# A change to a kernel

A Trainium2 kernel in raw Bass. Each change is traced through the code before it is run; then its result is given, and at the end why.

## The inputs

From the reference program:

~~~python
kernel_name = 'mk_gnn_resnorm_d2_gnn_r32_6052f0'
~~~

The reference program's inputs, by name, type and shape:

~~~text
x: float32 [3125, 128]
src: int32 [103125]
dst: int32 [103125]
edge_attr_20: float32 [103125, 20]
edge_weight: float32 [103125]
L0_gnn_W_in: float32 [128, 128]
L0_gnn_b_in: float32 [128]
L0_gnn_Wf1: float32 [20, 128]
L0_gnn_bf1: float32 [128]
L0_gnn_Wf2: float32 [128, 128]
L0_gnn_bf2: float32 [128]
L0_gnn_Wo1: float32 [128, 128]
L0_gnn_bo1: float32 [128]
L0_gnn_Wo2: float32 [128, 128]
L0_gnn_bo2: float32 [128]
L1_gnn_W1_w: float32 [128, 128]
L1_gnn_W1_b: float32 [128]
L1_gnn_W2_w: float32 [128, 128]
L1_gnn_W2_b: float32 [128]
L1_gnn_Watt_w: float32 [128, 128]
L1_gnn_Watt_b: float32 [128]
L1_gnn_a: float32 [256, 1]
~~~

## The kernel

This version passes the check below. Parts that the changes do not touch are left out, as marked.

~~~python
import math
from contextlib import ExitStack
import concourse.bass as bass
from concourse import mybir
F32 = mybir.dt.float32
BF16 = mybir.dt.bfloat16
I32 = mybir.dt.int32
I16 = mybir.dt.int16
U8 = mybir.dt.uint8
ALU = mybir.AluOpType
ACT = mybir.ActivationFunctionType
AX = mybir.AxisListType.X
P = 128
N, D = 3125, 128
NB = -(-N // P)
NP = NB * P
CB = 5
NC = NB // CB
CN = CB * P
Q = 126
QN = NB * Q
CQ = CB * Q
# ... lines 23 to 29 left out
TQ = HALF // P
TG = WG // P
PAD_DST = 4095
MR = D + 2
W = 6
KT = 3
NK = QN // W
# ... lines 37 to 43 left out
YARD = 17536
# ... lines 45 to 49 left out
HG = 5
HB = NB // HG
WN = 42
NWIN = -(-NP // WN)
RW = D + 1
# ... lines 55 to 70 left out
XR = 4
# ... lines 72 to 84 left out
CR = 4
EARLY = 2
TWICE = 8
def build(nc, a, out):
    ctx = ExitStack()
    with ctx:
        def sb(name, shape, dt=F32):
            return ctx.enter_context(nc.sbuf_tensor(name, shape, dt))
        def sem(name):
            return ctx.enter_context(nc.semaphore(name))
# ... lines 95 to 110 left out
        ps_d = ctx.enter_context(nc.psum_tensor("ps_d", [P, 2, 512], F32))
# ... lines 112 to 130 left out
        w1x = sb("w1x", [P, MR])
# ... lines 132 to 139 left out
        b1x = sb("b1x", [1, MR])
        b2 = sb("b2", [P, 1])
        c2row = sb("c2row", [1, D])
        cf_row = sb("cf_row", [1, D])
        cf_left = sb("cf_left", [1, D])
        cf_split = sb("cf_split", [1, 3, TQ, D], BF16)
        cf3 = sb("cf3", [P, TQ * D], BF16)
        wa2b = sb("wa2b", [P, P])
        agg_t = sb("agg_t", [P, NP])
        last_bases = sb("last_bases", [1, NB], I32)
        last_away = sb("last_away", [P, NB, KS[NS - 1] + 1])
        added = sems("added", XR)
        def scattered(r, halves):
            return 16 * sum(min(TQ, REAL - k * TQ) for k in range(r, halves, XR))
        def all_added(eng, halves):
            for r in range(XR):
                eng.wait_ge(added[r], scattered(r, halves))
        yard = sb("yard", [P, YARD])
        LK = KS[NS - 1]
        LATE_TILES = NB * LK + CB
        LATE_AT = [w * LK + max(0, w - (NB - CB)) for w in range(NB + 1)]
        LATE_K = [KF[NS - 1][w] for w in range(NB)]
        CHUNK_K = [LATE_K[c * CB] for c in range(NC)]
# ... lines 163 to 168 stand in the diff
            return eng.dma_start(late[:, LATE_AT[w]:LATE_AT[w] + LATE_K[w], :],
                                 table[NS - 1][bass.ds(base, LATE_K[w] * P), :].rearrange("(k p) d -> p k d", p=P)
                                 ).then_inc(late_in[w // CB], 16)
        edges = ctx.enter_context(ExitStack())
        def held(name, shape, dt=F32):
            return edges.enter_context(nc.sbuf_tensor(name, shape, dt))
        win_i = held("win_i", [P, NWIN], I32)
        win_off = held("win_off", [P, NWIN])
        src_col = held("src_col", [P, NT], I32)
        lo_f = held("lo_f", [P, NT])
        pos = held("pos", [P, NT], I32)
        bases = held("bases", [1, NS * NB], I32)
        bases_f = held("bases_f", [1, NS * NB])
        tot_row = held("tot_row", [1, NS * NB])
        tot_all = held("tot_all", [P, NS * NB])
        rounds = held("rounds", [1, 1], I32)
        passes = held("passes", [1, 1], I32)
        slot = held("slot", [P, NS, KM])
        away = held("away", [P, NS, NB, KM])
        w_col = held("w_col", [P, NT])
# ... lines 189 to 200 left out
        def window(first, w):
            start = nc.s_assert_within((first + w * WN) * 3, 0, (NP - WN) * 3, skip_runtime_bounds_check_because=(
                "base_row is at most NP - WN * (number of windows)"))
            return bass.ds(start, 3 * WN)
        def off_slots():
            for s in range(NS):
                k = KS[s] + 1
                ins = nc.vector.tensor_tensor(away[:, s, :, 0:k], slot[:, s, 0:k].unsqueeze(1).to_broadcast([P, NB, k]),
                                              tot_all[:, s * NB:(s + 1) * NB].unsqueeze(2).to_broadcast([P, NB, k]),
# ... lines 210 to 222 left out
        def plots(first):
            at = [first]
            def plot(shape, dt=F32, size=4):
                rows, count = shape[0], math.prod(shape[1:])
                words = -(-count * size // 4)
                flat = yard[0:rows, at[0]:at[0] + words]
                at[0] += words
                assert at[0] <= YARD
                if dt is not F32:
                    flat = flat.bitcast(dt)[:, 0:count]
                if len(shape) == 2:
                    return flat
                names = "abc"[0:len(shape) - 1]
                return flat.rearrange(f"p ({' '.join(names)}) -> p {' '.join(names)}",
                                      **{n: k for n, k in zip(names, shape[1:])})
            return plot, at
        plot, after = plots(0)
        win1 = plot([P, NB, NT], BF16, 2)
        tri_bf = plot([P, P], BF16, 2)
        sel = plot([R2, NB], BF16, 2)
        first_2 = plot([R2, NT], BF16, 2)
        early, _ = plots(after[0])
        dst_in_rows = early([NG, WG], I32)
        own = plot([P, NB, P])
        lo_i = plot([P, NT], I32)
        share = plot([1, NS * NB])
        slot_i = plot([P, KM], I32)
        round_i = plot([1, RMAX], I32)
        round_n = plot([1, RMAX])
        share_top = plot([1, 1])
# ... lines 253 to 258 stand in the diff
        blk_key = plot([P, NK])
        tid = plot([P, SC])
        iota_two = plot([P, (P + KW) // 2])
        iota_lo = iota_two.bitcast(BF16)[:, 0:P]
        iota_key = iota_two.bitcast(BF16)[:, P:P + KW]
        tile_of = plot([P, NK, KT], I16, 2)
        shared = after[0]
        plot, after = plots(shared)
        dst7 = plot([P, SC, P], I32)
        src7 = plot([P, SC, P], I32)
        work_i = plot([P, 3, SC * P], I32).rearrange("p u (c n) -> p u c n", c=SC)
        dst7_f = plot([P, SC, P])
        sixth = plot([P, SC, P])
        block6 = plot([P, SC, P])
        in6 = plot([P, SC, P])
        high = plot([P, SC])
        low = plot([P, SC])
        high_col = plot([P, SC])
        low_col = plot([P, SC])
        blk_first = plot([P, NK])
# ... lines 279 to 285 left out
        plot, _ = plots(shared)
        under = plot([P, 2 * SC, NK], BF16, 2).rearrange("p (u c) n -> p u c n", u=2)
        plot, _ = plots(shared + 5 * SC * P)
# ... lines 289 to 292 left out
        plot, after = plots(shared)
        key2 = plot([P, NPAIR, 2], BF16, 2)
        lo2 = plot([P, NPAIR, 2], BF16, 2)
        paired = after[0]
        pick = plot([P, SC, NPAIR], BF16, 2)
        plot, _ = plots(paired)
# ... lines 299 to 331 left out
        def own_product(b, k, bank):
# ... lines 333 to 336 left out
            for w in range(w0, w0 + nw):
                mm = nc.tensor.matmul(bank[:, (w - w0) * n:(w - w0 + 1) * n], sel[:, w:w + 1].to_broadcast([R2, P]), first_2[:, t0:t0 + n],
# ... lines 339 to 351 left out
        with ExitStack() as prep:
            def tmp(name, shape, dt=F32):
                return prep.enter_context(nc.sbuf_tensor(name, shape, dt))
# ... lines 355 to 373 left out
            RK_PREP = 17
# ... lines 375 to 378 left out
            x_in = sem("x_in")
# ... lines 380 to 397 left out
            rk = sem("rk")
# ... lines 399 to 409 left out
            def _(sp):
                sp.dma_start(w_in[:], a["L0_gnn_W_in"]).then_inc(x_in, 16)
                sp.dma_start(b_in_b[:], a["L0_gnn_b_in"].partition_broadcast(P)).then_inc(x_in, 16)
                sp.dma_start(x_t[:], a["x_t"]).then_inc(x_in, 16)
# ... lines 414 to 446 left out
                firsts = [value(sp, ctrl[0:1, i:i + 1], NP - WN) for i in range(2)]
                sp.wait_ge(wrote, 16 * (NS + NC - 1))
                sp.wait_ge(h_end_out, 16)
                for i in range(2):
                    sp.dma_start(h_win[:, i, :], h_rows[window(firsts[i], 0), :]).then_inc(win_in[i], 16)
# ... lines 452 to 461 left out
            def _(act):
# ... lines 463 to 471 left out
                def split_cf(k):
                    act.wait_ge(small, 14 + k)
                    left = (cf_row, cf_left, cf_left)[k]
                    nc.scalar.activation(cf_split[:, k, :, :], left[:].unsqueeze(1).to_broadcast([1, TQ, D]),
                                         ACT.Copy).then_inc(cf_ready, 1)
                def high_h(c):
                    act.wait_ge(h_here, c + 1)
                    nc.scalar.activation(h3(c)[:, :, 0:D], h_sum[:, c % 2, :, :],
                                         ACT.Copy).then_inc(h_hi, 1)
                def middle_h(c):
                    act.wait_ge(h_rest, c + 1)
                    nc.scalar.activation(h3(c)[:, :, D:2 * D], h_left[:, c % 2, :, :],
                                         ACT.Copy).then_inc(h_mid, 1)
                nc.scalar.preload_act_table_set("natural_log_exp_and_others")
                act.wait_ge(small, 1)
                nc.scalar.activation(agg_t[:], ones[:, 0:1].to_broadcast([P, NP]), ACT.Copy, scale=0.0).then_inc(agg_zero, 1)
# ... lines 488 to 502 left out
            def _(pool):
# ... lines 504 to 534 left out
                pool.wait_ge(rk, 3)
# ... lines 536 to 541 left out
            def _(pe):
# ... lines 543 to 554 left out
                pe.wait_ge(rk, 3)
# ... lines 556 to 567 left out
                pe.wait_ge(x_in, 48)
                h_chunk(0)
                pe.wait_ge(rk, 4)
# ... lines 571 to 577 left out
                pe.wait_ge(rk, 6)
# ... lines 579 to 596 left out
                pe.wait_ge(rk, 7)
# ... lines 598 to 607 left out
                pe.wait_ge(rk, 11)
# ... lines 609 to 612 left out
                pe.wait_ge(rk, 12)
# ... lines 614 to 616 left out
            def _(dve):
# ... lines 618 to 623 left out
                def rank_link(ins):
                    ranked[0] += 1
                    ins.then_inc(rk, 1)
                    dve.wait_ge(rk, ranked[0])
                def rows_h(c):
# ... lines 629 to 632 left out
                    nc.vector.tensor_tensor(h_sum[:, c % 2, :, :], h_bank(c).rearrange("p (b d) -> p b d", d=D),
                                            b_in_b[:].unsqueeze(1).to_broadcast([P, CB, D]), ALU.add).then_inc(h_here, 1)
# ... lines 635 to 684 left out
                assert done[0] == 4
# ... lines 686 to 697 left out
                assert ranked[0] == 4
# ... lines 699 to 711 left out
                assert done[0] == 12
# ... lines 713 to 721 left out
                assert ranked[0] == 6
# ... lines 723 to 726 left out
                assert done[0] == 13
# ... lines 728 to 730 left out
                assert ranked[0] == 7
                first_sums(0, RB[1])
                first_parts(0, RB[1])
                assert ranked[0] == 11
# ... lines 735 to 738 left out
                assert done[0] == 14
                nc.vector.tensor_copy(w1x[:, MR - 1:MR], s[:, 256:257])
                nc.vector.tensor_copy(b1x[:, D:D + 1], ones_row[:, 0:1])
                nc.vector.tensor_copy(b1x[:, MR - 1:MR], s[0:1, 260:261])
# ... lines 743 to 749 left out
                assert done[0] == 16
# ... lines 751 to 753 left out
                assert done[0] == 17
# ... lines 755 to 760 left out
                assert ranked[0] == 12
# ... lines 762 to 768 left out
                assert ranked[0] == RK_PREP
        steps = ctx.enter_context(ExitStack())
        ended = sem("ended")
        with ExitStack() as conv:
            def tmp(name, shape, dt=F32):
                return conv.enter_context(nc.sbuf_tensor(name, shape, dt))
# ... lines 775 to 777 left out
            x_rows = tmp("x_rows", [P, XR, TQ, RW])
# ... lines 779 to 790 left out
            assert P + NK + SC + KW + MAXP <= QT_LATE * P
# ... lines 792 to 880 left out
            def acc(first, count=1):
                return ps_d[:, 0, first * P:(first + count) * P]
# ... lines 883 to 889 left out
            RK_ALL = RK_PREP + 8
# ... lines 891 to 910 left out
            def cells(j, first):
                return stage[:, j, :, first:first + GB * W].rearrange("p h (b d) -> p b h d", d=W)
# ... lines 913 to 931 left out
            def keys(b):
                t0, t1 = BANKS[b]
                n = t1 - t0
                return nc.vector.tensor_tensor(
                    key2[:, t0 * TP:t1 * TP, :].rearrange("p (b k) u -> p b k u", k=KT),
                    ps_d[:, 0, 0:n * TP].rearrange("p (b k) -> p b k", k=KT).unsqueeze(3).to_broadcast(
                        [P, n * NKT, KT, 2]),
                    blk_key[:, t0 * NKT:t1 * NKT].unsqueeze(2).unsqueeze(3).to_broadcast([P, n * NKT, KT, 2]),
                    ALU.subtract)
            def los(b):
                t0, t1 = BANKS[b]
                n = (t1 - t0) * TP
                return nc.scalar.activation(lo2[:, t0 * TP:t1 * TP, :],
                                            ps_d[:, 1, 0:n].unsqueeze(2).to_broadcast([P, n, 2]), ACT.Copy)
            def one_hots(buf, pair, lo_numbers, key_numbers):
                at = pair if isinstance(pair, slice) else bass.ds(pair, GP)
                nc.vector.tensor_tensor(
                    oh_lo[:, buf, :, :].rearrange("p g (n u) -> p g n u", u=2),
                    lo2[:, at, :].unsqueeze(2).to_broadcast([P, GP, P // 2, 2]),
                    lo_numbers.rearrange("p (n u) -> p n u", u=2).unsqueeze(1).to_broadcast([P, GP, P // 2, 2]),
                    ALU.is_equal)
                return nc.vector.tensor_tensor(
                    oh_key[:, buf, :, :].rearrange("p g (n u) -> p g n u", u=2),
                    key2[:, at, :].unsqueeze(2).to_broadcast([P, GP, KW // 2, 2]),
                    key_numbers.rearrange("p (n u) -> p n u", u=2).unsqueeze(1).to_broadcast([P, GP, KW // 2, 2]),
# ... lines 957 to 973 left out
            def _(sp):
                n_win = value(sp, ctrl[0:1, NG:NG + 1], NWIN, 1)
                def load_window(i):
                    first = value(sp, ctrl[0:1, i:i + 1], NP - WN)
                    sp.dma_start(h_win[:, i % 2, :], h_rows[window(first, 0), :]).then_inc(win_in[i % 2], 16)
# ... lines 979 to 1019 left out
                def more_windows():
# ... lines 1021 to 1027 left out
                    with sp.Fori(0, NG) as i:
# ... lines 1029 to 1033 left out
                        first = value(sp, ctrl[0:1, bass.ds(i, 1)], NP - WN)
                        with sp.Fori(0, n_win) as w:
                            sp.wait_ge(win_used, i * n_win + w + 1)
                            sp.dma_start(h_win[:, 0, :], h_rows[window(first, w), :]).then_inc(g_win, 16)
# ... lines 1038 to 1044 left out
                def more_rounds(count, first):
                    with sp.Fori(0, count) as r:
                        sp.wait_ge(m_set, r * 2 + 2)
                        stand_alone(sp)
                        whole_round(r * (NS * NB) + first)
                with sp.If(n_win < 2):
                    one_window(range(MID // 2))
                with sp.If(n_win > 1):
# ... lines 1053 to 1055 left out
                    sp.wait_ge(rk, RK_ALL)
# ... lines 1057 to 1060 left out
                with sp.If(n_win < 2):
                    sp.wait_ge(rk, RK_ALL)
                    n_round = value(sp, rounds[0:1, 0:1], RMAX + 1, 1)
                    one_window(range(MID // 2, NG))
                    rest_of_window()
                    with sp.If(n_round > 1):
                        sp.wait_ge(back_out, len(SETS))
                        all_added(sp, NH)
                        more_rounds(n_round - 1, 0)
                for j in range(2):
                    sp.wait_ge(c_out[j], (NB + 1 - j) // 2 * 32)
                with sp.If(n_pass > 1):
                    with sp.Fori(1, n_pass) as k:
                        sp.wait_ge(l_key, k * len(BANKS))
                        stand_alone(sp)
                        with sp.Fori(0, NB) as t:
                            at = k * NB + t
                            sp.dma_start(stage[:, 0:1, :, :], c_tab[bass.ds(t, 1)].rearrange("a p h n -> p a h n")).then_inc(l_in, 16)
                            sp.wait_ge(l_add, at * TGR + (1 - NB) * TGR)
                            sp.dma_start(c_tab[bass.ds(t, 1)].rearrange("a p h n -> p a h n"),
                                         stage[:, 0:1, :, :]).then_inc(l_out, 16)
                            sp.wait_ge(l_mask, at + 1 - NB)
                            sp.dma_start(m_tab[bass.ds(t, 1)].rearrange("a p h n -> p a h n"),
# ... lines 1084 to 1095 stand in the diff
                def hidden(j, rows):
                    return nc.tensor.matmul(ps_v[:, j, :], wf1[:], rows, start=True, stop=True)
                def bias(j):
                    nc.tensor.matmul(ps_wh[:, j, 0, :], ones3[:], cf3[:], start=True, stop=False, skip_group_check=True)
                def gather(j, bank, rows, first_window):
                    for q in range(TQ):
                        mm = nc.tensor.matmul(ps_wh[:, bank, 1, q * D:(q + 1) * D], onehot_t[:, j, q * P:(q + 1) * P],
                                              rows, start=first_window and q == 0, stop=False,
                                              skip_group_check=True)
                    return mm
                def second(j):
                    for q in range(TQ):
                        mm = nc.tensor.matmul(ps_wh[:, j, 0, q * D:(q + 1) * D], filt[:, j, q * P:(q + 1) * P], wf2[:],
                                              start=False, stop=True, skip_group_check=True)
                    return mm
                def first_layer(k):
                    i, j = k // 2, k % 2
                    pe.wait_ge(f_in[i % 2], (i // 2 + 1) * 16)
                    pe.wait_ge(filt_done, k - 1)
                    hidden(j, f_t[:, i % 2, j * HALF:(j + 1) * HALF]).then_inc(v_done, 1)
# ... lines 1116 to 1239 left out
                def more_rounds(count, first):
                    with pe.Fori(0, count) as r:
                        whole_round(r * (NS * NB) + first)
                with pe.If(n_win < 2):
                    one_window(range(MID))
                with pe.If(n_win > 1):
                    more_windows()
                    whole_round(0, NS - 1)
                    pe.wait_ge(rk, RK_ALL)
# ... lines 1249 to 1252 left out
                with pe.If(n_win < 2):
                    pe.wait_ge(rk, RK_ALL)
# ... lines 1255 to 1276 left out
            def _(act):
                n_win = value(act, ctrl[0:1, NG:NG + 1], NWIN, 1)
                def weighted_h(j, bank, t):
                    for q in range(TQ):
                        copy = nc.scalar.activation(h_edge[:, j, q, :], ps_wh[:, bank, 1, q * D:(q + 1) * D], ACT.Copy,
# ... lines 1282 to 1286 left out
                def count_group(g):
# ... lines 1288 to 1291 left out
                    nc.scalar.activation(cells(t % 2, n * GB * W), counted(count_bank), ACT.Copy)
# ... lines 1293 to 1306 left out
                def put_lo(r, at):
                    return nc.scalar.activation(x_rows[:, r, :, D:RW], lo_f[:, at].rearrange("p (q a) -> p q a", a=1),
                                                ACT.Copy)
# ... lines 1310 to 1363 left out
            def _(dve):
# ... lines 1365 to 1372 left out
                def product(j, r):
                    return nc.vector.tensor_tensor(x_rows[:, r, :, 0:D],
# ... lines 1375 to 1395 left out
                def compare(out, lo, count, numbers):
                    return nc.vector.tensor_tensor(out, lo.unsqueeze(2).to_broadcast([P, count, P]),
                                                   numbers.unsqueeze(1).to_broadcast([P, count, P]), ALU.is_equal)
# ... lines 1399 to 1431 left out
                def table_link(ins):
                    tabled[0] += 1
                    ins.then_inc(rk, 1)
                    dve.wait_ge(rk, tabled[0])
# ... lines 1436 to 1440 left out
                def ranges_part(r):
# ... lines 1442 to 1463 left out
                    if r == 5:
# ... lines 1465 to 1467 left out
                        assert ranged[0] == CS_HIGH
# ... lines 1469 to 1483 left out
                    if r == 8:
                        link(nc.vector.tensor_tensor_scan(low_run, low_row, low_row, float(PAD_DST), ALU.min, ALU.min))
                        assert ranged[0] == CS_RUN
# ... lines 1487 to 1497 left out
                    if r == 11:
                        link(under_parts(0, 4, SC))
                        assert ranged[0] == CS_UNDER
# ... lines 1501 to 1504 left out
                    if r == 13:
# ... lines 1506 to 1511 left out
                        assert ranged[0] == CS_BELOW
# ... lines 1513 to 1525 left out
                    if r == 16:
# ... lines 1527 to 1529 left out
                        assert ranged[0] == CS_PASSES
# ... lines 1531 to 1550 left out
                def into(m):
# ... lines 1552 to 1556 left out
                    for c0, c1 in zip(runs, runs[1:]):
# ... lines 1558 to 1560 left out
                def rest_of_tables():
# ... lines 1562 to 1582 left out
                    assert tabled[0] == RK_ALL
# ... lines 1584 to 1663 left out
                def more_rounds(count, first):
                    with dve.Fori(0, count) as r:
# ... lines 1666 to 1673 left out
                        whole_round(r * (NS * NB) + first)
# ... lines 1675 to 1725 left out
            def _(pool):
# ... lines 1727 to 1738 left out
                def one_window():
                    for s in range(NS):
                        for k in range(2 * GS[s], 2 * GS[s + 1]):
# ... lines 1742 to 1745 left out
                            for q in range(min(TQ, REAL - k * TQ)):
                                scatter(s, pos[:, k * TQ + q:k * TQ + q + 1],
                                        x_rows[:, k % XR, q, :]).then_inc(added[k % XR], 16)
                def more_windows():
                    pool.sem_inc(g_room, 1)
                    for s in range(NS):
                        with pool.Fori(GS[s], min(GS[s + 1], NG - 1)) as i:
# ... lines 1753 to 1755 left out
                            for j in range(2):
                                for q in range(TQ):
                                    scatter(s, pos_now[:, j, q:q + 1], x_rows[:, j, q, :]).then_inc(g_put, 16)
# ... lines 1759 to 1762 left out
                    for t in range((NG - 1) * TG, REAL):
                        j, q = divmod(t - (NG - 1) * TG, TQ)
                        scatter(NS - 1, pos_now[:, j, q:q + 1], x_rows[:, j, q, :]).then_inc(g_put, 16)
# ... lines 1766 to 1776 left out
        x1 = room[:, 0, :].rearrange("p (b d) -> p b d", d=D)
        x1_t = room[:, 1, :]
        loan = sb("loan", [P, QN + NB * MR])
        s2_b = loan[:, 0:QN]
        msg_sb = loan[:, QN:QN + NB * MR].rearrange("p (b m) -> p b m", m=MR)
        gates = sb("gates", [P, QN])
        s1_gate = sb("s1_gate", [P, NB])
        s1_part = sb("s1_part", [P, NB])
        ln_eps = sb("ln_eps", [P, 1])
# ... lines 1786 to 1806 left out
        def refined(pool, mv, c, stats_done, rough, refine, rstd_done, before):
# ... lines 1808 to 1811 left out
            nc.gpsimd.tensor_tensor(ln_var[0:Q, r], mv[:, r, 1], ln_eps[0:Q, 0:1].to_broadcast([Q, CB]),
                                    ALU.add).then_inc(refine, 1)
            nc.gpsimd.tensor_scalar(ln_back[0:Q, r], mv[:, r, 0], -1.0, None, ALU.mult).then_inc(refine, 1)
            pool.wait_ge(rough, 2 * (before + c) + 2)
            pool.wait_ge(refine, n + 2)
            nc.gpsimd.tensor_tensor(ln_var[0:Q, r], ln_var[0:Q, r], here, ALU.mult).then_inc(refine, 1)
            pool.wait_ge(refine, n + 3)
            nc.gpsimd.tensor_tensor(ln_var[0:Q, r], ln_var[0:Q, r], here, ALU.mult).then_inc(refine, 1)
            pool.wait_ge(refine, n + 4)
            nc.gpsimd.tensor_scalar(ln_var[0:Q, r], ln_var[0:Q, r], -0.5, 1.5, ALU.mult, ALU.add).then_inc(refine, 1)
            pool.wait_ge(refine, n + 5)
            nc.gpsimd.tensor_tensor(here, ln_var[0:Q, r], here, ALU.mult).then_inc(refine, 1)
            pool.wait_ge(refine, n + 6)
            nc.gpsimd.tensor_tensor(ln_back[0:Q, r], ln_back[0:Q, r], here, ALU.mult).then_inc(rstd_done, 1)
        def slots(flat, rows, width):
            return flat[0:rows, 0:CB * P].rearrange("p (b n) -> p b n", n=P)[:, :, 0:width]
        with ExitStack() as nodes:
            def tmp(name, shape, dt=F32):
                return nodes.enter_context(nc.sbuf_tensor(name, shape, dt))
            bent = gates[:, :].rearrange("p (a k n) -> p a k n", a=5, k=2)
            n_abs = bent[:, 0, :, :]
            n_log = bent[:, 1:3, :, :]
            n_pos = bent[:, 3:5, :, :]
# ... lines 1835 to 1841 stand in the diff
            b1_b = tmp("b1_b", [P, MR])
            s2_lows = tmp("s2_lows", [P, NC])
            s2_low = tmp("s2_low", [P, 1])
            low_less = tmp("low_less", [P, 1])
            low_gate = tmp("low_gate", [P, 1])
            s1_top = tmp("s1_top", [P, 1])
            s1_all = tmp("s1_all", [1, 1])
            gate_top = tmp("gate_top", [P, 1])
            s1_bias = tmp("s1_bias", [P, 1])
            s2_bias = tmp("s2_bias", [P, 1])
            part_bias = tmp("part_bias", [P, 1])
            eps_part = tmp("eps_part", [P, 1])
            best = tmp("best", [P, NB])
            none_low = tmp("none_low", [P, NB])
            raised = tmp("raised", [P, NB])
            cand = tmp("cand", [P, NB])
            cand_max = tmp("cand_max", [P, 1])
            all_max = tmp("all_max", [1, 1])
            top_e = tmp("top_e", [P, 1])
            top_bent = tmp("top_bent", [P, 1])
            eps_bias = tmp("eps_bias", [P, 1])
            eps_raw = tmp("eps_raw", [Q, NB])
            eps_col = tmp("eps_col", [Q, NB])
# ... lines 1865 to 1886 stand in the diff
            late_ones = sem("late_ones")
            late_sum = sem("late_sum")
            late_out = sem("late_out")
            z_mm = sem("z_mm")
            z_sum = sem("z_sum")
            stats_done = sem("stats_done")
            rough = sem("rough")
            refine = sem("refine")
            rstd_done = sem("rstd_done")
            x1_done = sem("x1_done")
            xt_mm = sem("xt_mm")
            xt_done = sem("xt_done")
            xt_zero = sem("xt_zero")
            s2_mm = sem("s2_mm")
            s2_lowest = sem("s2_lowest")
            s2_done = sem("s2_done")
            msg_mm = sem("msg_mm")
            msg_done = sem("msg_done")
            gm = sem("gm")
            linked_done = sem("linked_done")
# ... lines 1907 to 1911 left out
            c_here = sems("c_here", CR)
# ... lines 1913 to 1935 left out
            def num(c, b, n):
                return ps_wh[0:Q, c % 2, b // 3, b % 3 * MR:b % 3 * MR + n]
            def sums_of(c, k):
                n = (3, 2)[k]
                return ps_wh[0:Q, c % 2, k, 0:n * MR].rearrange("p (b m) -> p b m", m=MR)[:, :, 0:D + 1]
            def part_of(n, c, b):
                return n[:, c % 2, :, :].rearrange("p k n -> p (k n)")[:, b * Q:(b + 1) * Q]
            z_flat = ps_v_flat
# ... lines 1944 to 1948 left out
            def o1_banks():
                return ps_wh[:, 1, :, 0:CQ // 2]
            def s2_banks():
                return ps_wh[:, 0, :, 0:CQ // 2]
            def msg_bank(k):
                return ps_wh[:, 1, k, 0:(3, 2)[k] * MR]
            @block.sync
            def _(sp):
                def load_mask(g):
                    if g >= 2:
                        sp.wait_ge(linked_done, (g - 1) * HG)
                    else:
                        sp.wait_ge(late_sum, NC)
                    sp.dma_start(mask[:, g % 2, :, :, :],
                                 m_tab[:, :, g * HG:(g + 1) * HG, :].rearrange("t p h n -> p t h n")).then_inc(
                                     mask_in[g % 2], 16)
                def load_counts(n):
                    c, h = UNITS[n]
                    if n >= CR:
                        sp.wait_ge(a_used, n - CR + 1)
                    else:
                        last = (n + 1) * CB * HG * Q
                        sp.wait_ge(late_sum, next((w // CB + 1 for w in range(NB) if LATE_AT[w + 1] * RW >= last), NC))
# ... lines 1972 to 1983 stand in the diff
                                          (masks - 1) * HG <= BESTS[n - CR]):
                        load_mask(masks)
                        masks += 1
                    load_counts(n)
                assert masks == HB
                whole = N // Q
                for c in range(NC):
                    sp.wait_ge(norm_done, c + 1)
                    if c == NC - 1:
                        sp.wait_ge(summed, 2 * NC + 1)
                    n = min(CB, whole - c * CB)
                    sp.dma_start(out[c * CQ:c * CQ + n * Q, :].rearrange("(b p) d -> p b d", p=Q),
                                 y[:, c * CB:c * CB + n, :]).then_inc(stored, 16)
                sp.dma_start(out[whole * Q:N, :], y[0:N - whole * Q, whole, :]).then_inc(stored, 16)
                sp.wait_ge(stored, (NC + 1) * 16)
            @block.gpsimd
            def _(pool):
                pool.wait_ge(ended, 1)
# ... lines 2002 to 2013 stand in the diff
                    refined(pool, mv2, c, stats_done, rough, refine, rstd_done, NC)
            @block.tensor
            def _(pe):
                def sums(c):
                    pe.wait_ge(late_ones, 2 * c + 2)
                    need(pe, late_out, c)
                    n = CHUNK_K[c]
                    for b in range(CB):
                        for k in range(n):
                            mm = nc.tensor.matmul(acc(c)[:, b * P:(b + 1) * P], late[:, LATE_AT[c * CB + b] + k, 0:D],
                                                  late_one[:, c % 2, b * n + k, :], start=k == 0, stop=k == n - 1,
                                                  skip_group_check=True)
                    mm.then_inc(late_sum, 1)
                def o1(c):
                    pe.wait_ge(late_out, c + 1)
                    if c:
                        pe.wait_ge(soft, 4 * c - 1)
                    for k in range(2):
                        mm = nc.tensor.matmul(o1_banks()[:, k, :], wo1[:],
                                              agg_t[:, c * CQ + k * (CQ // 2):c * CQ + (k + 1) * (CQ // 2)], start=True, stop=True)
                    mm.then_inc(o1_mm, 1)
                def z(c):
                    pe.wait_ge(soft, 4 * c + 4)
                    need(pe, z_sum, c)
                    for b in range(CB):
                        o = z_flat[0:Q, b * P:(b + 1) * P]
# ... lines 2040 to 2043 left out
                def turn(c):
                    pe.wait_ge(x1_done, c + 1)
                    need(pe, xt_done, c)
                    for b in range(CB):
                        mm = nc.tensor.matmul(turn_flat[:, b * P:b * P + Q],
                                              x1[0:Q, c * CB + b, :], ident[0:Q, 0:Q], is_transpose=True)
                    mm.then_inc(xt_mm, 1)
                def s2(c):
# ... lines 2052 to 2054 left out
                    for k in range(2):
                        mm = nc.tensor.matmul(s2_banks()[:, k, :], wa2b[:],
                                              x1_t[:, c * CQ + k * (CQ // 2):c * CQ + (k + 1) * (CQ // 2)],
                                              start=True, stop=True)
                    mm.then_inc(s2_mm, 1)
                def message(c):
                    pe.wait_ge(xt_done, min(c + 2, NC))
                    if c == NC - 1:
                        pe.wait_ge(xt_zero, 2)
                    pe.wait_ge(soft, 4 * NC - 1)
                    need(pe, msg_done, c)
                    for b in range(CB):
                        mm = nc.tensor.matmul(msg_bank(b // 3)[:, b % 3 * MR:(b % 3 + 1) * MR],
# ... lines 2068 to 2099 left out
                nc.tensor.matmul(ps_d[:, 1, P:2 * P], ones_row[:, 0:P], c2row[:], start=True, stop=True).then_inc(c2_mm, 1)
                nc.tensor.matmul(ps_d[:, 1, 2 * P:2 * P + MR], ones_row[:, 0:P], b1x[:], start=True,
                                 stop=True).then_inc(c2_mm, 1)
# ... lines 2103 to 2134 left out
                for n, (c, h) in enumerate(UNITS):
                    if c == 0:
                        pe.wait_ge(msg_scaled, (h + 1) * HG)
                    if h == 0 and c >= 2:
                        pe.wait_ge(raw_done, c - 1)
                    for k in range(HG):
                        pe.wait_ge(w_done, n * HG + k + 1)
                        for b in range(CB):
                            mm = nc.tensor.matmul(num(c, b, D + 1), c_in[:, n % CR, b, k, :], msg_sb[:, h * HG + k, 0:D + 1],
                                                  start=h == 0 and k == 0 and b % 3 == 0, stop=h == HB - 1 and k == HG - 1,
# ... lines 2145 to 2161 left out
            def _(act):
                def gate_chunk(c):
                    nc.scalar.activation(gates[:, c * CQ:(c + 1) * CQ], s2_b[:, c * CQ:(c + 1) * CQ], ACT.Exp,
                                         bias=s2_bias[:, 0:1], scale=SLOPE - 1.0).then_inc(gates_done, 1)
                def keep(c):
                    act.wait_ge(a_used, (c + 1) * HB)
                    nc.scalar.activation(raw[:, c, 0:3, :], sums_of(c, 0), ACT.Copy)
                    nc.scalar.activation(raw[:, c, 3:CB, :], sums_of(c, 1), ACT.Copy).then_inc(raw_done, 1)
                def divided(c):
                    act.wait_ge(inv_done, 2 * c + 2)
                    need(act, nt_mm, c)
                    for b in range(CB if c < NC - 1 else ACT_DIVIDES):
                        o = raw[:, c, b, 0:D] if c < KEPT else num(c, b, D)
                        ins = nc.scalar.activation(neigh[:, b, :], o, ACT.Copy, scale=inv[:, b:b + 1])
                    ins.then_inc(neigh_done, 1)
                def slope(c):
                    act.wait_ge(y_mm, c + 1)
                    need(act, summed, 2 * c)
                    nc.scalar.activation(sloped[:, :, :], out_flat(c)[0:Q, 0:CB * P].rearrange("p (b d) -> p b d", d=D),
                                         ACT.Copy, scale=SLOPE).then_inc(slope_done, 1)
                def softplus(c):
                    act.wait_ge(o1_mm, c + 1)
                    n = 4 * c
                    if c >= 2:
                        act.wait_ge(z_mm, c - 1)
                    need(act, soft, n)
                    nc.scalar.activation(n_abs[:, :, :], o1_banks(), ACT.Abs, bias=bo1[:, 0:1]).then_inc(soft, 1)
                    act.wait_ge(soft, n + 1)
                    nc.scalar.activation(n_exp[:, :, :], n_abs[:, :, :], ACT.Exp, scale=-1.0).then_inc(soft, 1)
                    nc.scalar.activation(n_pos[:, c % 2, :, :], o1_banks(), ACT.Relu, bias=bo1[:, 0:1]).then_inc(soft, 1)
                    act.wait_ge(soft, n + 2)
                    nc.scalar.activation(n_log[:, c % 2, :, :], n_exp[:, :, :], ACT.Ln, bias=1.0).then_inc(soft, 1)
                def normal(c, first=0, last=CB):
                    act.wait_ge(rstd_done, NC + c + 1)
                    for k in range(c * CB + first, c * CB + last):
                        ins = nc.scalar.activation(y[:, k, :], y[:, k, :], ACT.Identity, bias=ln_back[0:Q, k:k + 1],
                                                   scale=ln_rstd[0:Q, k:k + 1])
                    return ins
                def turned_rows(c):
                    act.wait_ge(xt_mm, c + 1)
                    nc.scalar.activation(x1_t[:, c * CQ:(c + 1) * CQ].rearrange("p (b n) -> p b n", n=Q),
                                         slots(turn_flat, P, Q), ACT.Copy).then_inc(xt_done, 1)
                def score_rows(c):
# ... lines 2205 to 2217 stand in the diff
                act.wait_ge(xt_zero, 1)
                inverse_deviation(act, mv, 0, stats_done, rough, 0)
                inverse_deviation(act, mv, 1, stats_done, rough, 0)
                softplus(3)
                turned_rows(0)
                softplus(4)
                inverse_deviation(act, mv, 2, stats_done, rough, 0)
                turned_rows(1)
                inverse_deviation(act, mv, 3, stats_done, rough, 0)
                score_rows(0)
                turned_rows(2)
                inverse_deviation(act, mv, 4, stats_done, rough, 0)
                score_rows(1)
                turned_rows(3)
                score_rows(2)
                turned_rows(4)
                score_rows(3)
                score_rows(4)
                act.wait_ge(gm, GM_S1 + 5)
                act.wait_ge(msg_done, NC)
                nc.scalar.activation(s1_gate[:], msg_sb[:, :, MR - 1], ACT.Exp, bias=s1_bias[:, 0:1],
                                     scale=1.0 - SLOPE).then_inc(parts_done, 1)
                nc.scalar.activation(s1_part[:], msg_sb[:, :, MR - 1], ACT.Exp, bias=part_bias[:, 0:1],
# ... lines 2241 to 2243 left out
                for b in range(NB):
                    nc.scalar.activation(msg_sb[:, b, 0:D + 1], msg_sb[:, b, 0:D + 1], ACT.Copy,
# ... lines 2246 to 2270 left out
                normal(NC - 1, 0, ACT_LAST).then_inc(norm_done, 1)
            @block.vector
            def _(dve):
                def ones(c):
                    dve.wait_ge(late_in[c], CB * 16)
                    if c >= 2:
                        dve.wait_ge(late_sum, c - 1)
                    n, at = CHUNK_K[c], LATE_AT[c * CB]
                    nc.vector.scalar_tensor_tensor(late_lo[:, c % 2, :, 0:n], last_away[:, c * CB:(c + 1) * CB, 0:n], 1000.0,
                                                   late[:, at:at + CB * n, D].rearrange("p (b k) -> p b k", k=n), ALU.mult,
                                                   ALU.add).then_inc(late_ones, 1)
                    dve.wait_ge(late_ones, 2 * c + 1)
                    nc.vector.tensor_tensor(late_one[:, c % 2, 0:CB * n, :].rearrange("p (b k) n -> p b k n", k=n),
                                            late_lo[:, c % 2, :, 0:n].unsqueeze(3).to_broadcast([P, CB, n, P]),
                                            iota_f[:, :].unsqueeze(1).unsqueeze(1).to_broadcast([P, CB, n, P]),
                                            ALU.is_equal).then_inc(late_ones, 1)
                def into(c):
                    dve.wait_ge(late_sum, c + 1)
                    o = agg_t[:, c * CB * P:(c + 1) * CB * P]
# ... lines 2290 to 2299 stand in the diff
                    dve.wait_ge(s2_done, c + 1)
                    nc.vector.tensor_reduce(s2_lows[:, c:c + 1], s2_b[:, c * CQ:(c + 1) * CQ], AX,
# ... lines 2302 to 2307 stand in the diff
                                                      b1_b[:, :].unsqueeze(1).to_broadcast([P, n, MR]), ALU.add)
                    ins.then_inc(msg_done, 1)
                def normal_rows(c):
                    dve.wait_ge(rstd_done, c + 1)
                    for k in range(c * CB, (c + 1) * CB):
# ... lines 2313 to 2318 stand in the diff
                ones(2)
                into(1)
                ones(3)
                into(2)
                ones(4)
                into(3)
                rows(0)
                rows(1)
                normal_rows(0)
                into(4)
                normal_rows(1)
                rows(2)
                rows(3)
                normal_rows(2)
                rows(4)
                normal_rows(3)
                message_rows(0)
                lows(0)
                normal_rows(4)
                message_rows(1)
# ... lines 2339 to 2349 left out
                def masked_best(h):
                    if h % HG == 0:
                        dve.wait_ge(mask_in[h // HG % 2], (h // HG // 2 + 1) * 16)
                    if h >= 2:
                        dve.wait_ge(linked_done, h - 1)
                    nc.vector.tensor_tensor_reduce(linked[:, h % 2, :].rearrange("p (t n) -> p t n", n=Q),
                                                   mask[:, h // HG % 2, :, h % HG, :],
                                                   s2_b.rearrange("p (t n) -> p t n", n=Q), 1.0, 0.0, ALU.mult,
                                                   ALU.max, best[:, h:h + 1]).then_inc(linked_done, 1)
                def weights(n):
# ... lines 2360 to 2364 left out
                    dve.wait_ge(c_here[n % CR], (n // CR + 1) * 16)
                    for k in range(HG):
                        counts_here = c_in[:, n % CR, :, k, :]
                        nc.vector.scalar_tensor_tensor(counts_here,
                                                       gates[:, c * CQ:(c + 1) * CQ].rearrange("p (t n) -> p t n", n=Q),
                                                       s1_gate[:, h * HG + k:h * HG + k + 1], counts_here, ALU.max,
                                                       ALU.mult).then_inc(w_done, 1)
                def candidates():
                    dve.wait_ge(linked_done, NB)
                    nc.vector.tensor_scalar(none_low[:], best[:], 0.5, LOW, ALU.is_lt, ALU.mult)
                    link(nc.vector.scalar_tensor_tensor(raised[:], best[:], low_less[:, 0:1], msg_sb[:, :, MR - 1], ALU.add,
# ... lines 2376 to 2378 left out
                    assert done[0] == GM_MAX
# ... lines 2380 to 2382 left out
                def guard_bias():
# ... lines 2384 to 2387 left out
                    assert done[0] == GM_EPS
# ... lines 2389 to 2428 left out
                def mix(c):
                    dve.wait_ge(nt_mm, c + 1)
                    need(dve, y_mm, c)
                    x = x1_t[:, c * CQ:(c + 1) * CQ].rearrange("p (b n) -> p b n", n=Q)
# ... lines 2433 to 2436 left out
                def finish_rows(c):
# ... lines 2438 to 2442 left out
                    nc.vector.tensor_tensor(y[:, c * CB:(c + 1) * CB, :], steep[:, :, :],
                                            x1[0:Q, c * CB:(c + 1) * CB, :], ALU.add).then_inc(summed, 1)
# ... lines 2445 to 2452 left out
                link(nc.vector.tensor_reduce(s1_top[:], msg_sb[:, :, MR - 1], AX, ALU.max))
                assert done[0] == GM_S1
# ... lines 2455 to 2457 left out
                assert done[0] == GM_S1 + 2
# ... lines 2459 to 2465 left out
                assert done[0] == GM_S1 + 5
                link(nc.vector.scalar_tensor_tensor(eps_part[:], part_bias[:], LN_GUARD, s1_bias[:], ALU.add, ALU.add))
                masked_best(1)
                assert EARLY == 2
# ... lines 2470 to 2496 left out
def kernel(**inputs):
# ... lines 2498 to 2508 left out
    arrays = {
        "x_rows": x, "x_t": x.T,
# ... lines 2511 to 2528 left out
~~~

## The check

Each version is built for the chip and then run in the instruction-level simulator with its race detector on. The run must end, and the outputs must be finite and agree with the reference within bounds. A version can fail by a data race, a semaphore race, a deadlock, NaN or inf, wrong values, a read of memory that it has not written, or a refusal by the build. The simulator fills memory that was never written with NaN and refuses most reads of bytes that still belong to an earlier tile. The race detector takes semaphore waits and drains, with what follows from them, as order. Queue order serves between TensorE's matmuls and transposes, except in the row-tile case below; on another engine it does not order a compute instruction's write after an earlier compute instruction's read, whatever the distance. It also counts as data races, when nothing orders them, two engines on one PSUM bank and 32-partition quadrant, reads included; two matmuls from different row tiles of one tiling mode into one bank and quadrant; and two Pool instructions in which different Q7 cores both read or both write the same 16 partitions, the cores being counted from each operand's start partition. A wait on an engine's compute instruction covers its earlier compute instructions. Most reads of SBUF or PSUM bytes last written under another tensor's name are refused, padding included.

## Change 1, to the kernel above

~~~diff
--- before.py
+++ after.py
@@ -163,6 +163,8 @@
         assert LATE_AT[NB] == LATE_TILES and all(LATE_K[w] == CHUNK_K[w // CB] for w in range(NB))
         late = yard[:, 0:LATE_TILES * RW].rearrange("p (t d) -> p t d", d=RW)
         late_in = sems("late_in", NC)
+        LATE_BY_ACT = [w for w in range(NB) if w % CB < 2]
+        LATE_BY_SP = [w for w in range(NB) if w % CB >= 2]
         def last_base(eng, w):
             return value(eng, last_bases[0:1, w:w + 1], TS[NS - 1] * P)
         def load_late(eng, base, w):
@@ -253,6 +255,9 @@
         over = plot([1, RMAX])
         extra_r = plot([1, 1])
         h3_end = plot([P, CB, 3 * D], BF16, 2)
+        X_AT = NB * HG * Q * CR * CB // NB + CQ
+        x_res = yard[:, X_AT:X_AT + NB * D].rearrange("p (b d) -> p b d", d=D)
+        x_node_in = sem("x_node_in")
         plot, after = plots(0)
         key_part = plot([P, 3, SC * P], BF16, 2).rearrange("p u (c n) -> p u c n", c=SC)
         lo_part = plot([P, SC, P], BF16, 2)
@@ -1084,12 +1089,13 @@
                                          linked_now[:, 0:1, :, :]).then_inc(l_out, 16)
                             sp.wait_ge(l_out, at * 32 + (1 - NB) * 32)
                             stand_alone(sp)
-                firsts = [last_base(sp, w) for w in range(CB)]
+                sp.dma_start(x_res[0:Q], a["x_rows"][0:QN, :].rearrange("(b p) d -> p b d", p=Q)).then_inc(x_node_in, 16)
+                firsts = [last_base(sp, w) for w in LATE_BY_SP]
                 sp.wait_ge(c_mm, NGR)
                 sp.wait_ge(c_sb, NGR)
                 all_added(sp, NH)
-                for w in range(CB):
-                    load_late(sp, firsts[w], w)
+                for first, w in zip(firsts, LATE_BY_SP):
+                    load_late(sp, first, w)
             @block.tensor
             def _(pe):
                 n_win = value(pe, ctrl[0:1, NG:NG + 1], NWIN, 1)
@@ -1835,7 +1841,6 @@
             mask_room = tmp("mask_room", [P, 2 * NB * HG * Q], U8)
             mask = mask_room[:, :].rearrange("p (u t h n) -> p u t h n", u=2, t=NB, h=HG)
             linked = agg_t[:, 0:QN].bitcast(BF16).rearrange("p (u n) -> p u n", u=2)
-            c2_b = tmp("c2_b", [P, D])
             st = tmp("st", [Q, CB, 6])
             mv = tmp("mv", [Q, NB, 2])
             mv2 = tmp("mv2", [Q, NB, 2])
@@ -1865,22 +1870,22 @@
             plot, after = plots(0)
             c_in = plot([P, CR * CB * HG * Q]).rearrange("p (r b h n) -> p r b h n", r=CR, b=CB, h=HG)
             assert LATE_TILES * RW <= after[0]
+            n_exp = plot([P, 2, CQ // 2])
+            assert after[0] == X_AT
             neigh = plot([P, CB, D])[0:Q]
             prod = plot([P, CQ])
             total = plot([P, CQ])
             sloped = plot([P, CB, D])[0:Q]
             steep = plot([P, CB, D])[0:Q]
-            n_exp = plot([P, 2, CQ // 2])
             late_lo = tmp("late_lo", [P, 2, CB, LK + 1])
             late_one = mask_room[:, 0:8 * CB * (LK + 1) * P].bitcast(F32).rearrange("p (u t n) -> p u t n", u=2, n=P)
             raw = tmp("raw", [Q, NC - 2, CB, D + 1])
             denom = tmp("denom", [Q, CB])
             inv = tmp("inv", [Q, CB])
             y = x1[0:Q, :, :]
-            x_in = sem("x_node_in")
             mask_in = sems("mask_in", 2)
             c2_mm = sem("c2_mm")
-            c2_sb = sem("c2_sb")
+            b1_sb = sem("b1_sb")
             x_c2 = sem("x_c2")
             o1_mm = sem("o1_mm")
             soft = sem("soft")
@@ -1972,12 +1977,7 @@
                     sp.dma_start(c_in[:, n % CR, :, :, :],
                                  c_tab[c * CB:(c + 1) * CB, :, h * HG:(h + 1) * HG, :].rearrange("t p h n -> p t h n")
                                  ).then_inc(c_here[n % CR], 16)
-                for w in range(CB, 2 * CB):
-                    load_late(sp, last_base(sp, w), w)
                 sp.wait_ge(ended, 1)
-                sp.dma_start(x1[0:Q, :, :], a["x_rows"][0:QN, :].rearrange("(b p) d -> p b d", p=Q)).then_inc(x_in, 16)
-                for w in range(3 * CB, NB):
-                    load_late(sp, last_base(sp, w), w)
                 masks = 0
                 for n in range(len(UNITS)):
                     while masks < HB and (masks < 2 and n == masks + 2 or masks >= 2 and n >= CR and
@@ -2002,12 +2002,6 @@
                 all_added(pool, NH)
                 nc.gpsimd.memset(ln_eps[:], EPS).then_inc(xt_zero, 1)
                 nc.gpsimd.memset(x1_t[:, QN:NP], 0.0).then_inc(xt_zero, 1)
-                pool.wait_ge(x_in, 16)
-                pool.wait_ge(c2_sb, 1)
-                for c in range(NC):
-                    xs = x1[0:Q, c * CB:(c + 1) * CB, :]
-                    nc.gpsimd.tensor_tensor(xs, xs, c2_b[0:Q, :].unsqueeze(1).to_broadcast([Q, CB, D]),
-                                            ALU.add).then_inc(x_c2, 1)
                 for c in range(NC):
                     refined(pool, mv, c, stats_done, rough, refine, rstd_done, 0)
                 for c in range(NC - 1):
@@ -2205,13 +2199,14 @@
                     act.wait_ge(s2_mm, c + 1)
                     nc.scalar.activation(s2_b[:, c * CQ:(c + 1) * CQ].rearrange("p (k n) -> p k n", k=2), s2_banks(),
                                          ACT.Copy).then_inc(s2_done, 1)
+                act.wait_ge(rk, RK_ALL)
+                firsts = [last_base(act, w) for w in LATE_BY_ACT]
                 act.wait_ge(ended, 1)
                 all_added(act, NH)
-                for w in range(2 * CB, 3 * CB):
-                    load_late(act, last_base(act, w), w)
-                act.wait_ge(c2_mm, 2)
-                nc.scalar.activation(c2_b[:], ps_d[:, 1, P:2 * P], ACT.Copy)
-                nc.scalar.activation(b1_b[:], ps_d[:, 1, 2 * P:2 * P + MR], ACT.Copy).then_inc(c2_sb, 1)
+                for first, w in zip(firsts, LATE_BY_ACT):
+                    load_late(act, first, w)
+                act.wait_ge(x_c2, 1)
+                nc.scalar.activation(b1_b[:], ps_d[:, 1, 2 * P:2 * P + MR], ACT.Copy).then_inc(b1_sb, 1)
                 softplus(0)
                 softplus(1)
                 softplus(2)
@@ -2290,10 +2285,10 @@
                     nc.vector.tensor_tensor(o, acc(c), o, ALU.add).then_inc(late_out, 1)
                 def rows(c):
                     dve.wait_ge(z_mm, c + 1)
-                    dve.wait_ge(x_c2, c + 1)
-                    xs = x1[0:Q, c * CB:(c + 1) * CB, :]
-                    nc.vector.tensor_tensor(xs, z_flat[0:Q, 0:CB * P].rearrange("p (b d) -> p b d", d=D), xs,
-                                            ALU.add).then_inc(z_sum, 1)
+                    dve.wait_ge(x_c2, 1)
+                    nc.vector.tensor_tensor(x1[0:Q, c * CB:(c + 1) * CB, :],
+                                            z_flat[0:Q, 0:CB * P].rearrange("p (b d) -> p b d", d=D),
+                                            x_res[0:Q, c * CB:(c + 1) * CB, :], ALU.add).then_inc(z_sum, 1)
                     dve.wait_ge(z_sum, c + 1)
                     stats(dve, x1, st, mv, c, stats_done, 0)
                 def lows(c):
@@ -2302,6 +2297,8 @@
                                             ALU.min).then_inc(s2_lowest, 1)
                 def message_rows(c):
                     dve.wait_ge(msg_mm, c + 1)
+                    if c == 0:
+                        dve.wait_ge(b1_sb, 1)
                     for k, n in ((0, 3), (1, 2)):
                         at = c * CB + 3 * k
                         ins = nc.vector.tensor_tensor(msg_sb[:, at:at + n, :], msg_bank(k).rearrange("p (b d) -> p b d", b=n),
@@ -2313,6 +2310,11 @@
                         ins = nc.vector.tensor_scalar(x1[0:Q, k, :], x1[0:Q, k, :], mv[:, k, 0:1], ln_rstd[0:Q, k:k + 1],
                                                       ALU.subtract, ALU.mult)
                     ins.then_inc(x1_done, 1)
+                dve.wait_ge(x_node_in, 16)
+                dve.wait_ge(c2_mm, 2)
+                nc.vector.tensor_tensor(x_res[0:Q], x_res[0:Q],
+                                        ps_d[0:Q, 1, P:2 * P].unsqueeze(1).to_broadcast([Q, NB, D]),
+                                        ALU.add).then_inc(x_c2, 1)
                 ones(0)
                 ones(1)
                 into(0)
~~~

### Trace

1. Hunks in diff order.
   - LATE_BY_ACT (w % 5 < 2, 10 tiles) and LATE_BY_SP (15 tiles).
   - `x_res`, a view of `yard` at `X_AT`, and semaphore `x_node_in`, both defined early.
   - SP, edge block: loads `x_res` and issues 15 late tiles.
   - `c2_b` goes.
   - `n_exp` moves ahead of `neigh`; `c2_sb` becomes `b1_sb`; the rebinding of `x_in` goes.
   - SP, node block: the x1 load and 15 late loads go.
   - Pool: the c2 additions go.
   - ACT: 10 late loads, then `b1_b` after `x_c2`.
   - DVE `rows`: sums z (PSUM) and `x_res` into `x1`.
   - `message_rows(0)` waits `b1_sb`.
   - DVE: one addition into `x_res` before `ones(0)`.

2. Yard arithmetic. `c_in` takes CR·CB·HG·Q = 4·5·5·126 = 12600 words. `n_exp` takes 2·315 = 630, so after[0] is 13230. `X_AT` = 25·5·126·4·5//25 + 630 = 12600 + 630 = 13230. `assert after[0] == X_AT` holds. `x_res` spans 13230 to 13230 + 3200 = 16430, below YARD = 17536. `assert LATE_TILES * RW <= after[0]` still stands before `n_exp`, so the late tiles end by 12600. No overlap with `n_exp` or `x_res`.

3. Does the early `x_res` DMA hit yard bytes still used by the counting? It is issued before `sp.wait_ge(c_mm, NGR)`. But SP has already passed `c_out[j] >= (NB + 1 - j) // 2 * 32`: 416 for j=0 and 384 for j=1, which is 32 for each of 13 + 12 = 25 tiles. The outgoing count tables depend on the copies into `stage`, and those on the count matmuls, so the one-hot reads are behind it. With n_pass > 1, the loop ends each pass with `sp.wait_ge(l_out, at * 32 + (1 - NB) * 32)`. Prep's `h3_end` lies in the same yard; SP waits `h_end_out` 16 in the prep block. The exact placement of some plots (lines 279-331) is left out; nothing printed keeps a reader after these waits.

4. Do tiles that formerly loaded after `ended` now land too early? SP issues all 15 after `c_mm`, `c_sb` and `all_added(sp, NH)`. Those guard the count's operands and the scattered tables. The earlier tiles 5 to 9 were also loaded before `ended`, but that alone does not clear higher addresses. Of the yard plots printed, those of the sort and the pairs feed the count or tables that SP has waited for; `h3_end` is covered in step 3. ACT's ten come after `ended` and `all_added(act, NH)`. No live reader is visible.

5. Coverage: tile 0 ACT, 1 ACT, 2 to 4 SP; middle 10, 11 ACT, 12 to 14 SP; last 20, 21 ACT, 22 to 24 SP. Each chunk gets five increments of 16 = 80 on `late_in[c]`, and `ones(c)` waits `CB * 16` = 80. The Trainium skill warns that a partial count on a shared semaphore does not say which DMA landed; 80 is the full sum of that semaphore, so all five landed. No other loader of these tiles remains.

6. Base registers. ACT reads `last_bases` after the new `act.wait_ge(rk, RK_ALL)`; SP waited `rk` in both branches. `last_bases` is a lasting tensor. Fifteen values on SP and ten on ACT are held at once; formerly SP held five and then took others one by one. Whether a register limit bites is not shown by any printed line.

7. DVE addition: `x_res` in SBUF plus `ps_d[0:Q, 1, P:2P]`, one PSUM input, fp32 output, shapes [126, 25, 128] throughout. Legal, since the Trainium skill permits one PSUM tensor input to a VectorE instruction. Data: `x_node_in >= 16` covers the sole DMA; `c2_mm >= 2` covers both bank-1 matmuls. The in-place add is read by `rows` after `dve.wait_ge(x_c2, 1)`.

8. PSUM bank 1 of `ps_d`: could DVE and ACT read it together? ACT's `b1_b` read waits `x_c2`, which the DVE read raises on completion. PE `sums(0)` waits `late_ones` 2, raised by DVE after that addition, so PE does not write under the DVE read wherever `acc(c)` lies. Under the ACT read it depends on `acc(c)`, which is left out. The former ACT read had no order with `sums(0)` either, since `late_in[0]` came from SP; had `acc` touched bank 1, that version would have raced, so the passing check places it elsewhere.

9. What if `turn_flat`, also left out, lies in that bank? The old order ran `c2_sb`, Pool, `x_c2`, `rows`, `x1_done`. Now `turn(0)` waits `x1_done` 1, from `normal_rows(0)`, which waits `rstd_done`, from Pool `refined`, which waits `rough`, from ACT `inverse_deviation(0)`. That is after the `b1_b` activation on the ACT queue, and a wait on an engine's compute instruction covers its earlier compute instructions. The order is rebuilt through another chain.

10. Deadlock. DVE waits SP's `x_node_in` (no node-block dependency) and PE's `c2_mm`. The c2 matmuls stand at block level ahead of the left-out lines 2103-2134; `sums` is only defined above. If some call to `sums` preceded them in lines 2068-2099, a cycle would form, but no printed line shows one. ACT waits `x_c2` only after issuing its late loads, so `late_in` does not depend on `x_c2`. No cycle in the printed lines.

11. `x1` is now written first by DVE rather than by a DMA after `ended`. `room` may share bytes with the edge tensors. `rows(0)` waits `z_mm`; `z` waits `soft` 4; ACT's softplus comes after `ended` and `all_added`. Order is kept. All 126 partitions and 25 blocks are written by five `rows` before the reads, under the same tensor name.

12. Later reuse of `x_res` bytes: `neigh`, `prod`, `total`, `sloped`, `steep` fill 13230 to 16410. Their writers follow `inv_done`, `nt_mm` or `y_mm`, all downstream of the messages, hence of `rows(4)`. DVE itself passes `dve.wait_ge(z_sum, c + 1)` after each read, so even its own later writes are ordered by a wait rather than by the queue.

13. `b1_b`: ACT writes it, raises `b1_sb`, and `message_rows(0)` waits it; later chunks follow on the same engine. The removed Pool wait took `x_c2` to 5; the sole remaining increment is 1 and every wait asks 1. `c2_b` and `c2_sb` have no surviving printed use. `n_exp` in its new bytes is written after `ended` and read only under `soft` waits.

14. Weighing. No fault follows from the printed lines. The riskiest new access is the `x_res` DMA into the yard before the edge block ends; the `c_out` waits close it. Second are the `ps_d` bank-1 readers, closed by `act.wait_ge(x_c2, 1)` and the `rough` chain. The remaining doubt is a yard tenant or an early PE call in unseen lines. The forecast is that this version should pass.

Verdict before the run: it passes the check (chance of passing: 77 in 100).

### Result

The version failed with a data race.

~~~text
RaceCondition: Single-core race (core 0)
READ(ln_eps) without proper synchronization with prior op WRITE(ln_eps) which is Pool instruction #842, but this READ is only synchronized with Pool instructions through #35.
Prior Instruction I-31131 :  PL Memset wait:S[added3]>=3200 out=[dt.float32@ln_eps_set:[[1, 128], [1, 1]]] mode=Const constant=925353388  update:S[xt_zero]++1
Current Instruction I-31134 :  PL TensorTensor wait:S[stats_done]>=2 out=[dt.float32@ln_var_set:[[25, 126], [1, 5]]] in=[dt.float32@mv_set+1:[[50, 126], [2, 5]], dt.float32@ln_eps_set:[[1, 126], [0, 5]]] op=AluOpType.add  update:S[refine]++1
~~~

## Trying a fix

Pool's first addition in `refined`, which waits `stats_done` >= 2, reads `ln_eps` without an order after Pool #842, the memset that raises `xt_zero`; that wait brings order only through Pool #35. Before the change, Pool raised `x_c2` after both memsets, DVE's `rows` waited for it, and `stats_done` carried that order back to Pool. The change deletes Pool's additions and lets DVE raise `x_c2`, so the return path no longer passes the memset. ACT's `act.wait_ge(xt_zero, 1)` helps only through `rough`, which Pool awaits after this read. The repair can make Pool wait for its own memsets. Count 2 covers both `xt_zero` increments. The other memset, on the tail of `x1_t`, is already covered: PE's last `message` waits `xt_zero` 2. One wait before both loops covers every later `refined` read of `ln_eps`.

~~~diff
--- before.py
+++ after.py
@@ -2003,4 +2003,5 @@
                 nc.gpsimd.memset(ln_eps[:], EPS).then_inc(xt_zero, 1)
                 nc.gpsimd.memset(x1_t[:, QN:NP], 0.0).then_inc(xt_zero, 1)
+                pool.wait_ge(xt_zero, 2)
                 for c in range(NC):
                     refined(pool, mv, c, stats_done, rough, refine, rstd_done, 0)
~~~

Both increments come from Pool instructions ahead of the wait, whose own waits do not depend on `refined`, so no cycle arises, and the count of 2 matches the one PE already uses. The new wait orders every `ln_eps` read in `refined` after its memset. The run had already passed the `x_res` load, its addition and the first `rows`. What remains is a later access that leaned on the old `x_c2` chain, likely in lines left out; that risk is modest. Chance of passing: 85 in 100.

The patched version passed the check.

The pass confirms that the missing order on `ln_eps` was the only fault the check found; the patched version was not run on a chip. The patch cures it with one wait. The count of 2 also waits for the memset of the `x1_t` tail, which `refined` does not read, so slightly more order is added than the pair needs. Nothing of the change is given up, and the printed code shows no other place to mend.

## Why change 1 failed

The deciding rule comes from the check and the message: Pool queue order does not order a read after a write. A wait on an engine's compute instruction covers its earlier compute instructions, and by that rule the five Pool additions into `x1` had protected these lines: they stood behind the memsets, and `rows` waited for them.

On the chip: the Trainium skill's GPSIMD page says consecutive Pool instructions do not synchronise different Q7 cores. Both operands here start at partition 0, so each core reads what it wrote itself, and the hazard between different cores does not arise here. Harm on a chip therefore seems unlikely; this was not run.

The trace in hindsight. Step 13 stopped short: "The removed Pool wait took `x_c2` to 5; the sole remaining increment is 1 and every wait asks 1." What took `x_c2` to 5 was five Pool increments, not a Pool wait; the other counts hold, but the step did not ask what else rested on Pool raising it.

Step 9 came close: it followed `rstd_done`, `refined` and `rough`, but only to order `b1_b` before `turn(0)`. No step asked what orders the first printed instruction of `refined`, `nc.gpsimd.tensor_tensor(ln_var[0:Q, r], mv[:, r, 1], ln_eps[0:Q, 0:1]...`, after the memset. The waits inside `refined` on `refine`, before each use of a result that Pool computes there, showed that Pool order alone was not relied on.

Step 14 was false where it said "No fault follows from the printed lines", put the remaining doubt only in "a yard tenant or an early PE call in unseen lines" and forecast a pass: the fault lay between two printed Pool instructions.

The recounts of steps 2, 3, 5 and 12 hold.

To carry over. When a change moves a semaphore's increments from one engine to another, list the first engine's earlier reads and writes that the old waits also covered. Then check every later access that conflicts with one of them, including accesses on that same engine.
